# A change to a kernel

A Trainium2 kernel in Tile. Each change is traced through the code before it is run; then its result is given, and at the end why.

## The inputs

From the reference program:

~~~python
kernel_name = 'mk_gnn_resnorm_d1_gnn_r16_4ca5b6'
~~~

The reference program's inputs, by name, type and shape:

~~~text
x: float32 [3125, 768]
src: int32 [53125]
dst: int32 [53125]
edge_type_3: int32 [53125]
L0_gnn_W1: float32 [3, 768, 768]
L0_gnn_q1: float32 [768, 4]
L0_gnn_k1: float32 [768, 4]
L0_gnn_b1: float32 [768]
L0_gnn_W2: float32 [3, 768, 768]
L0_gnn_q2: float32 [768, 1]
L0_gnn_k2: float32 [768, 1]
L0_gnn_b2: float32 [768]
~~~

## The kernel

This version passes the check below. Parts that the changes do not touch are left out, as marked.

~~~python
from bisect import bisect_right
from contextlib import ExitStack
import concourse.bass as bass
import concourse.tile as tile
from concourse import mybir
from concourse._compat import with_exitstack
from concourse.masks import make_identity
F32 = mybir.dt.float32
F32R = mybir.dt.float32r
F16 = mybir.dt.float16
BF = mybir.dt.bfloat16
I32 = mybir.dt.int32
AF = mybir.ActivationFunctionType
ALU = mybir.AluOpType
AX = mybir.AxisListType
ENG = mybir.EngineType
PSUM = bass.MemoryType.PSUM
DRAM = bass.MemoryType.DRAM
P = 128
NEG_SLOPE = 0.2
EPS = 1e-16
LN_EPS = 1e-5
BIG = float(2**100)
NOWHERE = 1 << 13
GRP = 8
class Counted:
    def __init__(self, engine):
        self.engine, self.cycles, self.done = engine, 0, []
    def add(self, i, to, moving):
        n = 1
        for k in to.shape[1:]:
            n *= k
        if moving.dtype == F32:
            n *= 4
            if to.shape[0] <= 32:
                n //= 4
        self.cycles += max(n, 64)
        self.done.append((self.cycles, i.ins.name))
        return i
    def matmul(self, to, weights, moving, **more):
        return self.add(self.engine.matmul(to, weights, moving, **more), to, moving)
    def transpose(self, to, a, unit):
        return self.add(self.engine.transpose(to, a, unit), to, a)
    def before(self, cycles):
        i = bisect_right(self.done, (cycles, "~"))
        return self.done[i - 1][1] if i else None
def _index(ap):
    return bass.IndirectOffsetOnAxis(ap=ap, axis=0)
SL = 17
CAP = SL * P
SLF = 14
FRONT = 256
BACK = CAP + P + 256
WINDOW = ((0,), (0,), (0,), (0, 1), (0, 1), (1,), (1,), (1,), (1, 2), (1, 2), (2,), (2,), (2, 3), (2, 3), (3,), (3,),
          (3,))
NARROW = ((0,), (0, 1), (0, 1), (1, 2), (1, 2), (2,), (2, 3), (3,), (3, 4), (3, 4), (4, 5), (4, 5), (5, 6), (5, 6),
# ... lines 57 to 68 stand in the diff
          "warm": (9, 6),
          "w2": 17.05}
STEPS3 = {"f": -13,
          "marks": -5,
          "q": (-12, -6.4, -3.5, -2),
          "s": (1.9, 2.2, 2.3, 2.4, 5.6, 5.7, 9.5),
          "round": 0.9,
          "r": (16.7, 16.7, 16.72, 17.3, 17.5, 17.6, 17.55, 21.4, 18.96, 21.5),
          "t": (25.6, 25.7, 27.5),
          "d": ((34, 36, 3), (36.4, 39.4, 6), (39.8, 41.2, 3)),
          "y": (41.3, 45, 45.1, 46, 46.1),
          "x": 48}
@with_exitstack
def kernel_body(
    ctx: ExitStack,
    tc: tile.TileContext,
    x: bass.AP,
    x_t: bass.AP,
    w1_t: bass.AP,
    src: bass.AP,
    dst: bass.AP,
    etype: bass.AP,
    layers,
    out: bass.AP,
):
    nc = tc.nc
    N, D = x.shape
    R = layers[0]["W"].shape[0]
    E = src.shape[0]
    NB = (N + P - 1) // P
    NP = NB * P
    DT = D // P
    HALF = D // 2
    l1, l2 = layers
    H1 = l1["H"]
    F1 = D // H1
    EP = 125
    ET = E // EP
    assert EP * ET == E and D % P == 0 and H1 == 4 and l2["H"] == 1 and R == 3
    RW = D + 4
    HW = RW // 2
    EARLY = 6
    GB = NB - 4
    NX = 14
    CW = F1 + 1
    LL = FRONT + E + BACK
    NK = (NB - 1) * SL + SLF
    V, S, G, T = nc.vector, nc.scalar, nc.gpsimd, Counted(nc.tensor)
    OOB = float(1 << 20)
    dram = ctx.enter_context(tc.tile_pool(name="fdram", bufs=1, space=DRAM))
    keep = ctx.enter_context(tc.tile_pool(name="keep", bufs=1))
    first_rows = {0: 0, 1: 1, 2: 2}
    ed_d = dram.tile([4, LL], F32, name="ed_d")
    dr_d = dram.tile([1, LL], BF, name="dr_d")
    tab1 = dram.tile([NP * R, RW], F32, name="ftab1")
    tab2 = dram.tile([NP * R, RW], F32, name="ftab2")
    xb_d = dram.tile([NP + P, D], F32, name="xb_d")
    q1_d = dram.tile([NP + P, H1 * R * 3], BF, name="q1_d")
    w2_d = dram.tile([R * DT * P, 2 * D], F32, name="w2_d")
    ident = keep.tile([P, P], F32, name="fident")
    make_identity(nc, ident)
    row = keep.tile([P, P], F32, name="frow")
    G.iota(row, pattern=[[1, P]], base=0, channel_multiplier=0, allow_small_or_imprecise_dtypes=True)
    col = keep.tile([P, 1], F32, name="fcol")
    G.iota(col, pattern=[[0, 1]], base=0, channel_multiplier=1, allow_small_or_imprecise_dtypes=True)
# ... lines 134 to 155 left out
    PIECES1 = [(0, i * HW, HW) for i in range(4)] + [(1, 0, HW), (1, HW, WB - HW)]
    PIECES2 = [(i * HW, min(HW, 2 * (D + R) - i * HW)) for i in range(4)]
# ... lines 158 to 166 left out
    class Buffers:
# ... lines 168 to 177 left out
        def free(self, *key):
            self.spare.append(self.at.pop(key))
            self.go()
        def go(self):
            while self.waiting and (self.spare or self.waiting[0][0] == "x"):
                kind, i = key = self.waiting.pop(0)
                if kind == "x":
                    x_load(i, share[6 + 2 * i])
                    continue
                self.at[key] = self.spare.pop(0)
                if kind == "W":
# ... lines 189 to 196 left out
    def x_split(b, to):
        xt[b] = to
        raw = xs.pop(b).rearrange("p (t n) -> p t n", t=DT)
        S.copy(to[:, 0], raw)
        V.tensor_sub(to[:, 1], raw, to[:, 0].bitcast(F32))
    def prepare(work, pools, wide, half):
# ... lines 203 to 221 left out
        V.tensor_scalar(dB, di, BIG, None, op0=ALU.mult)
# ... lines 223 to 233 left out
        V.scalar_tensor_tensor(rx, si, float(R), ti, op0=ALU.mult, op1=ALU.add)
# ... lines 235 to 270 left out
    def times(to, a, parts):
        n = 0
        for i, hl in enumerate(parts):
# ... lines 274 to 280 left out
    def weights_kq(buf, work, psum, kqr, kqs, split, piece, rows_out, more):
# ... lines 282 to 290 left out
        def turn(m):
# ... lines 292 to 301 left out
            for c in range(2):
                i = 2 * m + c
                hi, lo = (w[:, :, :F1] for w in heads(t + c, r))
                own = buf["W", i].rearrange("p (h f) -> p h f", h=H1)
                S.copy(hi, own)
                (V if i % 3 == 2 else G).tensor_sub(lo, own, hi.bitcast(F32))
                buf.free("W", i)
            for i in range(2):
# ... lines 310 to 316 left out
                S.copy(to[0], raw)
# ... lines 318 to 322 left out
        def product(m):
            r, t = divmod(2 * m, DT)
            pk = psum.tile([P, 512], F32, name="bank", bufs=2)[:, :2 * P]
            times(pk, kqs, parts.pop(m))
            sm = work.tile([P, 2 * P], F32, name="sm", bufs=2)
            S.copy(sm[:16], pk[:16, :2 * P])
            prod[m] = r, t, sm
        def place(r, t, sm):
# ... lines 331 to 338 left out
            for a, (hi, lo) in ((w[:, :, :H1], [m[:, t:t + 2, o * RW + F1:(o + 1) * RW:CW] for m in weights[k]]),
# ... lines 340 to 342 left out
        def placed(m):
            place(*prod.pop(m))
        warm(STEPS2["warm"][0])
        turn(0)
        turn(1)
        product(0)
        warm(STEPS2["warm"][1])
        turn(2)
        product(1)
        warm(STEPS2["warm"][1])
# ... lines 353 to 358 left out
        for r in range(1, R):
            m = 3 * r
            for j in range(4):
                piece()
                rows_out(1)
                if j < 3:
                    turn(m + j)
# ... lines 366 to 437 left out
    def q_load(b, to):
        a_st[b]["q"] = to
        nc.sync.dma_start(to, a_st[b].pop("at"))
    def feature_rows(t):
        if t < H1:
            return [(0, t * F1, P)]
        o = P - (F1 - P)
        return [(0, (2 * (t - H1)) * F1 + P, F1 - P), (o, (2 * (t - H1) + 1) * F1 + P, F1 - P)]
# ... lines 446 to 469 left out
    def d_row(o, q, b, p, po):
        S.copy(o[:, :HW], po[:, :HW])
        to = tab1[b * P * R:(b + 1) * P * R, :].rearrange("(p r) f -> p r f", r=R)
        nc.sync.dma_start(to[:, p // 2, p % 2 * HW:(p % 2 + 1) * HW], o[:, :HW])
        if p == len(PIECES1) - 1:
            q1s = q.tile([P, H1 * R, 3], BF, name="q1s", bufs=2)
            split3([q1s[:, :, i] for i in range(3)], po[:, HW:HW + H1 * R], q, [P, H1 * R])
            nc.sync.dma_start(q1_d[b * P:(b + 1) * P, :], q1s.rearrange("p k s -> p (k s)"))
    def stretches(rows, at_, a, e):
        i = a
        while i < e:
            c = at_(i) % len(rows)
            k, c = rows[c]
            n = 1
            while i + n < e and rows[at_(i + n) % len(rows)][0] is k and rows[at_(i + n) % len(rows)][1] == c + n:
# ... lines 485 to 487 left out
    def phase1(pre, work, psum, left, due, more):
        st = a_st
# ... lines 490 to 492 left out
        outs = [share[i][:, c * HW:(c + 1) * HW] for i in range(3) for c in range(2)]
        def a_index(b):
            s = st[b]
# ... lines 496 to 500 left out
        def a_index2(b):
            pT = st[b]["pi"]
            c = SL
            V.tensor_scalar(dl[:, b, :], pT[:, c:2 * c], 1.0 / BIG, n_all[:, b:b + 1], op0=ALU.mult,
                            op1=ALU.subtract)
            inv = work.tile([P, SL], F32, name="inv", bufs=2)
            V.tensor_scalar(inv, dl[:, b, :], float(P), OOB, op0=ALU.is_ge, op1=ALU.mult)
# ... lines 508 to 513 left out
        def c_next(b):
            nx, dw = c_st.pop(b)
# ... lines 516 to 519 left out
            V.tensor_scalar(m, nx, 1.0 / BIG, lim, op0=ALU.mult, op1=ALU.min)
            own = work.tile([P, 1], F32, name="own", bufs=2)
            V.tensor_scalar(own, m, BIG, None, op0=ALU.mult)
            V.tensor_scalar(dw[:k], dw[:k], own[:k], 0.0, op0=ALU.is_lt, op1=ALU.add, accum_out=counts[:k, 0:1])
            line = work.tile([32, 32], F32, name="line", bufs=1)
# ... lines 525 to 551 left out
        def a_q(b):
            s = st[b]
# ... lines 554 to 558 left out
        def a_oh(b):
            s = st[b]
# ... lines 561 to 564 left out
        def a_q2(b):
            s = st[b]
# ... lines 567 to 573 left out
        def a_q3(b):
            s = st[b]
# ... lines 576 to 579 left out
            for c in range(2):
                n = min(hs, SL - c * hs)
                V.tensor_tensor(tq[:, c * hs:c * hs + n],
                                pq[:, c, :n * nq].rearrange("p (j h k) -> p j h k", j=n, h=H1),
                                s["oh"][:, c * hs:c * hs + n, None, :].to_broadcast([P, n, H1, R * 3]), op=ALU.mult)
            V.tensor_reduce(pall[:, b], tq, AX.X, ALU.add)
        spare = {NB - 2: dict(name="kq2", bufs=1), NB - 1: dict(name="w2hl", bufs=1)}
        def d_load(b):
            n = {GB + 1: 8, GB + 2: 6}.get(b, 7 if b % 2 else None)
            x_load(b, work.tile([P, D], F32, name="xr", bufs=1) if n is None else share[n])
# ... lines 590 to 612 left out
        def w_split(i):
            w = w2.pop(i)
            r, t = divmod(i, DT)
            if r < WHOLE:
                hl = work.tile([P, 2, D], F32R, name="w2hl", bufs=1)
                S.copy(hl[:, 0, :], w)
                V.tensor_sub(hl[:, 1, :], w, hl[:, 0, :].bitcast(F32))
            for s in range(2):
                j = work.tile([P, D], BF, name="w2j", bufs=1)
                V.scalar_tensor_tensor(j, w, 1.0, kq2[:, s, :], op0=ALU.mult, op1=ALU.mult,
# ... lines 623 to 631 left out
        def when(n, f, *a):
            ev.setdefault(n, []).append((f, a))
# ... lines 634 to 636 left out
        for b in range(NB):
# ... lines 638 to 650 left out
            for n, f in zip(k, (s_load1, q_at, q_load1, a_q, a_oh, a_q2, a_q3)):
# ... lines 652 to 663 left out
        for p, (r, f, n) in enumerate(((0, 0, HW), (0, HW, D - HW), (1, 0, HW), (1, HW, D - HW))):
# ... lines 665 to 667 left out
        for n in range(2, max(max(ev), 6 * NB) + 1):
# ... lines 669 to 673 left out
            while len(due) > (n < 6 * NB - EARLY - 1):
                d_row(outs[len(outs_used) % len(outs)], work, *due.pop(0))
# ... lines 676 to 681 left out
    def phase2(work, psum):
        bias1 = work.tile([P, F1], F32, name="fbias1", bufs=1)
        def bias_load():
            for h in range(H1):
                nc.sync.dma_start(bias1[32 * h:32 * h + 32],
                                  l1["b"][None, h * F1:(h + 1) * F1].to_broadcast([32, F1]))
# ... lines 688 to 697 left out
        st = {}
        blk = {}
# ... lines 700 to 712 left out
            return [(j, WINDOW[j][0]) for j in r] + [(j, WINDOW[j][1]) for j in r if len(WINDOW[j]) > 1]
        def f_load(b, u):
            a, e = part(b, u)
            f = st["f", b, u] = exbuf.tile([H1 * (SL - CUT), 3 * P + 1], F32, name="f", bufs=2)
            nc.sync.dma_start(f[:H1 * (e - a)], at(ed_d, 3, a * P - P - 1, [[P, e - a], [0, H1], [1, 3 * P + 1]],
                                                   start(b, regs)))
        def alpha(b, u):
            if u == 0:
                st["a", b] = work.tile([P, SL, H1], F32, name="a", bufs=2)
            a = st["a", b]
            i, e = (0, CUT + 1) if u == 0 else (CUT + 1, slots(b))
            for i_, e_, g in stretches(ring, lambda j: base(b) + j, i, e):
                key = g.rearrange("p n (h f) -> p n h f", h=H1)[:, :, :, F1]
                V.tensor_add(a[:, i_:e_], pall[:, b, i_:e_], key)
                V.memset(key, 1.0)
            V.scalar_tensor_tensor(als[b % 2][:, 1 + i:1 + e], a[:, i:e], NEG_SLOPE, a[:, i:e], op0=ALU.mult, op1=ALU.max)
        def turn(b, u):
            a, e = part(b, u)
            n = H1 * (e - a)
            pa = st["pa", b, u] = psum.tile([P, 512], F32, name=f"pa{u}", bufs=1)
            for c in range(3):
                T.transpose(pa[:n, c * P:(c + 1) * P],
                            als[b % 2][:, a + c:e + c].rearrange("p j h -> p (j h)"), ident)
        def scan(b, u):
            a, e_ = part(b, u)
            n = H1 * (e_ - a)
            pa, f = st["pa", b, u], st.pop(("f", b, u))[:n]
            F = work.tile([H1 * (SL - CUT), 3 * P], F32, name="F", bufs=1)[:n]
            V.tensor_tensor_scan(F, f[:, 0:3 * P], pa[:n, :3 * P], -3e38, op0=ALU.add, op1=ALU.max)
            B = work.tile([H1 * (SL - CUT), 2 * P], F32, name="B", bufs=1)[:n]
            V.tensor_tensor_scan(B[:, ::-1], f[:, P + 1:3 * P + 1][:, ::-1], F[:, P:3 * P][:, ::-1], -3e38,
                                 op0=ALU.add, op1=ALU.max)
            e = st["e", b, u] = work.tile([H1 * (SL - CUT), P], F32, name="e", bufs=2)[:n]
            V.tensor_sub(e, pa[:n, P:2 * P], B[:, :P])
            S.activation(e, e, AF.Exp)
        def back(b, u):
            e = st.pop(("e", b, u))
            n = e.shape[0]
            T.transpose(st["pa", b, u][:, 3 * P:3 * P + n], e, ident[:n, :n])
        def marks(b):
            o = st["marks", b] = work.tile([P, 24, 32], F32, name="marks", bufs=1)
            n = 0
            for u in range(2):
                at_ = places(b, u)
                i = 0
                while i < len(at_):
                    e, (j, t) = i, at_[i]
                    while e < len(at_) and at_[e] == (j + e - i, t):
                        e += 1
                    V.tensor_tensor(o[:, n + i:n + e, :], row[:, None, 32 * t:32 * t + 32].to_broadcast([P, e - i, 32]),
                                    dl[:, b, j:j + e - i, None].to_broadcast([P, e - i, 32]), op=ALU.is_equal)
                    i = e
                n += len(at_)
        def weigh(b, u):
            a, e_ = part(b, u)
            n = H1 * (e_ - a)
            sel = st["sel", b, u] = work.tile([P, 13, H1, 32], F32, name="sel", bufs=2)
            p = st.pop(("pa", b, u))[:, 3 * P:3 * P + n].rearrange("p (j h) -> p j h", h=H1)
            at_ = places(b, u)
            off = u * len(places(b, 0))
            i = 0
            while i < len(at_):
                e, j = i, at_[i][0]
                while e < len(at_) and at_[e][0] == j + e - i:
                    e += 1
# ... lines 778 to 791 stand in the diff
                    acc[c] = psum.tile([P, 512], F32, name=f"acc{c}", bufs=1)
                last = [x for x in every if x[1] == t][-1]
                for h in range(H1):
                    i_ = T.matmul(acc[c][32 * h:32 * h + 32, t % 2 * CW:(t % 2 + 1) * CW], sel[:, mine.index((j, t)), h, :],
                                  row_at(base(b) + j)[:, h * CW:(h + 1) * CW], start=((j, t) == own[0]),
                                  stop=((j, t) == last), skip_group_check=True)
                    tc.declare_no_dep(i_.ins, landed[b, j], reason="the ones of this slot wait for its rows")
        first_row = work.tile([P, NB], F32, name="first_row", bufs=1)
        moved = work.tile([P, NB], F32, name="moved", bufs=1)
        to2, part2 = (pall[:, c * 7:(c + 1) * 7].rearrange("p b j h -> p (b j h)")[:, :NB * SL].rearrange(
            "p (b j) -> p b j", b=NB) for c in range(2))
        def moves():
            V.tensor_scalar(first_row, n_all[:, :NB], float(R), None, op0=ALU.mult)
            V.tensor_sub(moved[:, 1:], first_row[:, :NB - 1], first_row[:, 1:])
            V.tensor_single_scalar(moved[:, 1:], moved[:, 1:], float(P * R), op=ALU.add)
            V.tensor_copy(to2, ridx)
        def move(b):
            V.tensor_scalar(part2, ridx, first_row[:, b:b + 1], moved[:, b:b + 1], op0=ALU.is_ge, op1=ALU.mult)
            V.tensor_add(to2, to2, part2)
            if b == NB - 1:
# ... lines 812 to 828 stand in the diff
            S.activation(s["ey"], s["y"][:, :, :F1], AF.Exp)
        def busy(n):
            po = banks[0]
            for _ in range(n):
                T.matmul(po[:, :P], ident, ident, start=True, stop=True)
        def turned(s, c):
            for t in range(4):
                T.transpose(s["pt"][:, c, t * P:(t + 1) * P], s["y"][:, t, c * P:(c + 1) * P], ident)
        def high_parts(s, c):
            hT = s["hT"].rearrange("p s t (w i) -> p s t w i", i=32)
            pt = s["pt"][:, c].rearrange("p (w h i) -> p h w i", h=H1, i=32)
            if c == 0:
                S.copy(hT[:, 0, :H1], pt)
                return
            for u in range(2):
                p = slice(64 * u, 64 * u + 64)
                S.copy(hT[p, 0, H1:], pt[p, u::2])
        def low_parts(s, c):
            hT = s["hT"].rearrange("p s t (w i) -> p s t w i", i=32)
            pt = s["pt"][:, c].rearrange("p (w h i) -> p h w i", h=H1, i=32)
            if c == 0:
                V.tensor_sub(hT[:, 1, :H1], pt, hT[:, 0, :H1].bitcast(F32))
                return
            for u in range(2):
                p = slice(64 * u, 64 * u + 64)
                V.tensor_sub(hT[p, 1, H1:], pt[p, u::2], hT[p, 0, H1:].bitcast(F32))
        def e_h(b):
            s = blk[b]
            V.tensor_scalar(s["ey"], s["ey"], 1.0, -1.0, op0=ALU.min, op1=ALU.add)
            y, ey = s["y"], s["ey"]
            V.scalar_tensor_tensor(y[:, :, F1:], y[:, :, P:F1], 0.0, ey[:, :, P:], op0=ALU.max, op1=ALU.add)
            V.scalar_tensor_tensor(y[:, :, :F1], y[:, :, :F1], 0.0, ey, op0=ALU.max, op1=ALU.add)
        def h_row(b):
            s = blk[b]
            s["rows"] = tab2[b * P * R:(b + 1) * P * R, :].rearrange("(n r) f -> n r f", r=R)
            to = s["rows"][:, WHOLE, :D].rearrange("(w i) (h f) -> h i w f", i=32, h=H1)
            for h in range(H1):
                nc.sync.dma_start(to[h], s["y"][32 * h:32 * h + 32, :, :F1])
        def e_t(b):
            s = blk[b]
            s["pt"] = psum.tile([P, 2, 512], F32, name="pt", bufs=1)
            s["hT"] = work.tile([P, 2, DT, P], F32R, name="hT", bufs=2)
            for c in range(2):
                turned(s, c)
        def e_s(b):
            for c in range(2):
                high_parts(blk[b], c)
        def e_s2(b):
            for c in range(2):
                low_parts(blk[b], c)
        def d_products(b):
            s = blk[b]
            hT = s["hT"]
            for p, (f, n) in enumerate(PIECES2):
                po = s["po", p] = banks[p % 2]
                i = 0
                for t in range(DT):
                    for k, w in ((0, 0), (0, 1), (1, 0)):
                        T.matmul(po[:, :n], hT[:, k, t, :], weights[0][w][:, t, f:f + n], start=(i == 0),
                                 stop=(i == 3 * DT - 1))
                        i += 1
                        yield
        def d_part(b):
            s = blk[b]
            if "parts" not in s:
                s["parts"] = d_products(b)
            next(s["parts"])
        def d_row(b, p):
            s = blk[b]
            po = s["po", p]
            r, c = divmod(p, 2)
            n = HW if c == 0 else D + 1 - HW
            S.copy(rows[r][:, c * HW:c * HW + n], po[:, :n])
            if c == 1:
                nc.sync.dma_start(s["rows"][:, r, :], rows[r])
        def d_tail(b, p):
            s = blk[b]
            po = s.pop(("po", p))
            n = D + 1 - HW
            if p == 1:
                t = tails[b % 2]
                V.tensor_copy(t[:, 0:1], po[:, n:n + 1])
                V.tensor_copy(q2f[:, b, 0:2], po[:, n + 1:n + 3])
                nc.sync.dma_start(s["rows"][:, WHOLE, D:], t)
            if p == 3:
                V.tensor_copy(q2f[:, b, 2:3], po[:, n:n + 1])
        ev = []
        def when(k, f, *a):
            ev.append((k, len(ev), f, a))
        when(10, bias_load)
        late = 15
        when(base(late), moves)
        for i in range(NB - 1):
            when(base(late) + STEPS2["move"] + i * (NB - 1 - late) * SL / (NB - 2), move, i + 1)
        when(NK + 1, moved_all)
# ... lines 924 to 945 stand in the diff
            when(base(NB - 1) + STEPS2["w2"] + 0.3 * i, w2_load, i)
        for k, _, f, a in sorted(ev, key=lambda e: e[:2]):
            f(*a)
    def x_load3(b):
        nc.sync.dma_start(xbs[b % len(xbs)], nodes(b, xb_d))
    def phase3(work, psum):
        w2 = w2_rows()
        rows = [w.bitcast(F32).rearrange("p t w -> p (t w)").rearrange("p (n f) -> p n f", f=RW) for w in weights[0]]
        ring = [(t, i) for t in rows for i in range(DT * WA // RW)]
        ring += [(extra, i) for i in range(-(-DT * D // RW), NX)] + [(shared, i) for i in range(len(xbs), 9)]
        spare_rows = work.tile([P, 4, RW], F32, name="spare_rows", bufs=1)
        ring += [(spare_rows, i) for i in range(4)]
        als = [work.tile([P, SL + 3], F32, name=f"al2_{i}", bufs=1) for i in range(2)]
        for t in als:
            V.memset(t, 0.0)
        blk = {b: {} for b in range(NB)}
        st = {}
        stored = []
        landed = {}
        one = work.tile([P, P], F32, name="one", bufs=1)
        V.memset(one, 1.0)
        def places(b):
            w = [list(x) for x in NARROW[:slots(b)]]
            w[-1] += range(w[-1][-1] + 1, 8)
            return [(j, x[0]) for j, x in enumerate(w)] + [(j, t) for j, x in enumerate(w) for t in x[1:]]
        def runs(b):
            o = places(b)
            a = 0
            while a < len(o):
                e, (j, t) = a, o[a]
                while e < len(o) and o[e] == (j + e - a, t):
                    e += 1
                yield a, e, j, t
                a = e
        def turns(b):
            o = [[x for x in sorted(places(b)) if x[1] // 2 == t] for t in range(4)]
            return [[x[i] for x in o if i < len(x)] for i in range(max(map(len, o)))]
        def row_at(k):
            t, i = ring[k % len(ring)]
            return t[:, i, :]
        near = work.tile([P, NB, SL], F32, name="near", bufs=1)
        V.tensor_single_scalar(near, dl, 255.0, op=ALU.min)
        whole = work.tile([P, 2, NB, SL], F32, name="whole", bufs=1)
        V.tensor_scalar(whole[:, 0], rel, float(WHOLE), 256.0, op0=ALU.is_equal, op1=ALU.mult)
        V.tensor_scalar(whole[:, 1], whole[:, 0], -1.0, 256.0, op0=ALU.mult, op1=ALU.add)
        for u in range(2):
            V.tensor_add(whole[:, u], whole[:, u], near)
        n_places = max(len(places(b)) for b in range(2))
        code = work.tile([P, NB, n_places], F32, name="code", bufs=1)
        for g, b in ((slice(0, 1), 0), (slice(1, NB), 1)):
            for a, e, j, t in runs(b):
                V.tensor_single_scalar(code[:, g, a:e], whole[:, t % 2, g, j:j + e - a], -16.0 * t, op=ALU.add)
        wide = [min(x[0], 6) for x in NARROW]
        asked = work.tile([P, NB, SL], F32, name="asked", bufs=1)
        V.scalar_tensor_tensor(asked, rel, 256.0, near, op0=ALU.mult, op1=ALU.add)
        for j in range(SL):
            if wide[j]:
                V.tensor_single_scalar(asked[:, :, j], asked[:, :, j], -16.0 * wide[j], op=ALU.add)
        span = 32 + 16 * (8 - wide[SLF - 1] - 2)
        node = work.tile([P, R, span], F32, name="node", bufs=1)
        for r in range(R):
            V.tensor_single_scalar(node[:, r], row[:, :span], 256.0 * r, op=ALU.add)
        bank = psum.tile([P, 512], F32, name="bc", bufs=1)
        wanted = bank[:, 448:480]
# ... lines 1010 to 1014 left out
        V.tensor_single_scalar(hi, hi, 16, op=ALU.bitwise_and)
# ... lines 1016 to 1041 left out
        def a_q3(b, a, e):
# ... lines 1043 to 1046 left out
            for j in range(a, e):
# ... lines 1048 to 1050 left out
                V.scalar_tensor_tensor(junk, node[:, :, :n], asked[:, b, j:j + 1], q[:, :, n0:n0 + n],
                                       op0=ALU.is_equal, op1=ALU.mult, accum_out=s["qe"][:, j:j + 1])
        def a_alpha(b):
# ... lines 1054 to 1060 left out
            V.scalar_tensor_tensor(al[:, 1:SL + 1], a, NEG_SLOPE, a, op0=ALU.mult, op1=ALU.max)
# ... lines 1062 to 1081 left out
        def marks(b):
            n = len(places(b))
            o = blk[b]["marks"] = work.tile([P, 32, 32], F32, name="marks", bufs=2)
            V.tensor_tensor(o[:, :n], wanted[:, None, :].to_broadcast([P, n, 32]),
                            code[:, b, :n, None].to_broadcast([P, n, 32]), op=ALU.is_equal)
        def weigh(b):
            o = blk[b]["marks"]
            p = blk[b]["pa"][:, 3 * P:3 * P + SL]
            at_ = places(b)
            a = 0
            while a < len(at_):
                e, j = a, at_[a][0]
                while e < len(at_) and at_[e][0] == j + e - a:
                    e += 1
                u = o[:, a:e]
                V.tensor_tensor(u, u, p[:, j:j + e - a, None].to_broadcast([P, e - a, 32]), op=ALU.mult)
                a = e
        def sums(b, i):
            s = blk[b]
            if i == 0:
                s["acc"] = [psum.tile([P, 2, 512], F32, name=f"acc{u}", bufs=1) for u in range(2)]
            at_ = places(b)
            for o in turns(b)[i:i + 1]:
                for c in range(2):
                    for j, w in o:
                        u = w % 2
                        t = w // 2
                        own = [x for x in sorted(at_) if x[1] == w]
                        m = T.matmul(s["acc"][u][32 * t:32 * t + 32, c, :HALF + 2 * c], s["marks"][:, at_.index((j, w)), :],
                                     row_at(base(b) + j)[:, c * HALF:][:, :HALF + 2 * c], start=((j, w) == own[0]),
                                     stop=((j, w) == own[-1]))
                        tc.declare_no_dep(m.ins, landed[b, j], reason="the scores of this slot wait for its rows")
        def r_own(b, c):
# ... lines 1115 to 1117 left out
            S.activation(s["A"][:, c], s["acc"][0][:, c, :HALF], AF.Identity, scale=half[:, 1:2])
        def r_other(b, c):
            s = blk[b]
            V.scalar_tensor_tensor(s["A"][:, c], s["acc"][1][:, c, :HALF], half[:, 0:1], s["A"][:, c],
                                   op0=ALU.mult, op1=ALU.add)
        def r_zc(b):
            s = blk[b]
            s["z"] = work.tile([P, 2], F32, name="z", bufs=2)
            for u in range(2):
                V.tensor_copy(s["z"][:, u:u + 1], s["acc"][u][:, 1, HALF + 1:HALF + 2])
# ... lines 1128 to 1131 left out
        def r_z2(b):
            s = blk[b]
            z = s["zz"] = work.tile([P, 2], F32, name="zz", bufs=2)
            V.tensor_scalar(z[:, 0:1], bank[:, 384:385], EPS, None, op0=ALU.add)
            V.scalar_tensor_tensor(z[:, 1:2], z[:, 0:1], LN_EPS, z[:, 0:1], op0=ALU.mult, op1=ALU.mult)
# ... lines 1137 to 1139 left out
        def r_plus(b, u):
            y = blk[b]["y"].rearrange("p (c f) -> p c f", c=2)
            V.scalar_tensor_tensor(y, blk[b]["acc"][u][:, :, :HALF], half[:, u:u + 1], y, op0=ALU.mult, op1=ALU.add)
# ... lines 1143 to 1150 left out
        def r_high(b, c):
# ... lines 1152 to 1155 left out
            S.copy(halves(s["AT"][:, f]), halves(s["pt"][:, f])[:, :, ::-1, :])
        def d_part(b):
# ... lines 1158 to 1169 left out
        def windows():
            lim = work.tile([P, 2, SL], F32, name="lim", bufs=1)
            for j in range(SL):
                assert {w // 2 for w in NARROW[j]} <= set(WINDOW[j])
# ... lines 1174 to 1190 left out
        def e_y(b):
            s = blk[b]
            V.tensor_add(s["y"], s["D"][:, :D], s["y"])
        def e_n(b):
# ... lines 1195 to 1201 left out
            s["sd"] = work.tile([P, 1], F32, name="sd", bufs=2)
            V.tensor_add(s["sd"], s["mv"][:, 1:2], s["zz"][:, 1:2])
        def e_sd(b):
            sd = blk[b]["sd"]
            S.activation(sd, sd, AF.Sqrt)
# ... lines 1207 to 1210 left out
        def e_low(b):
            s = blk[b]
            sd = s["sd"]
            V.reciprocal(sd, sd)
            s["low"] = work.tile([P, 1], F32, name="low", bufs=2)
            V.scalar_tensor_tensor(s["low"], s["mv"][:, 0:1], -1.0, sd, op0=ALU.mult, op1=ALU.mult)
        def e_out(b):
            s = blk[b]
            y = s["y"]
            if b < NB - 1:
                S.activation(y, y, AF.Identity, bias=s["low"], scale=s["sd"])
            else:
                S.activation(y[:, :HALF], y[:, :HALF], AF.Identity, bias=s["low"], scale=s["sd"])
                V.tensor_scalar(y[:, HALF:], y[:, HALF:], s["sd"], s["low"], op0=ALU.mult, op1=ALU.add)
# ... lines 1225 to 1236 left out
        def when(k, f, *a):
            ev.append((k, len(ev), f, a))
        for b in range(NB):
            e = base(b) + slots(b)
            t = STEPS3
            for i, (k, f, m) in enumerate(zip(t["q"], (a_q, a_q2, a_q3, a_q3), ((), (), (0, 9), (9, SL)))):
                when(max(e + k, 0.05 + 0.05 * i + 1.5 * b), f, b, *m)
            when(max(e + t["f"], 0.2 + 1.5 * b), f_load, b)
            when(max(e + t["marks"], 0.5 + 1.5 * b), marks, b)
            for k, f in zip(t["s"], (a_alpha, a_turn, a_scan, a_exp, a_back, weigh)):
                when(e + k, f, b)
            for i in range(8):
                when(e + t["s"][6] + i * t["round"], sums, b, i)
            for k, f, *c in zip(t["r"], (r_own, r_own, r_zc, r_z, r_z2, r_x, r_other, r_other, r_plus, r_plus),
                                (0, 1, (), (), (), (), 0, 1, 1, 0)):
                when(e + k, f, b, *(x for x in c if x != ()))
            for c in range(2):
                for k, f in zip(t["t"], (r_turn, r_high)):
                    when(e + k + c * 0.01, f, b, c)
            n = 0
            for i, o, m in t["d"]:
                for j in range(m):
                    when(e + i + (o - i) * j / m, d_part, b)
                    n += 1
            assert n == 2 * DT
            for k, f in zip(t["y"], (e_y, e_n, e_sd, e_low, e_out)):
# ... lines 1263 to 1267 left out
        for k, _, f, a in sorted(ev, key=lambda e: e[:2]):
            f(*a)
    with tc.manual_schedule():
        with tc.tile_pool(name="share", bufs=1) as pool:
# ... lines 1272 to 1276 left out
            with tc.tile_pool(name="wbuf", bufs=1) as wbuf:
                weights[0] = [wbuf.tile([P, DT, WA], F32R, name=f"wa{s}") for s in "HL"]
                with tc.tile_pool(name="wrest", bufs=1) as wrest, tc.tile_pool(name="pre", bufs=1) as pre:
# ... lines 1280 to 1295 left out
                    ) as psum:
# ... lines 1297 to 1302 left out
                        outs = [share[i][:, c * HW:(c + 1) * HW] for i in (6, 8) for c in range(2)]
                        shown = []
                        def rows_out(n):
                            while len(due) > n:
                                d_row(outs[len(shown) % 4], work, *due.pop(0))
# ... lines 1308 to 1317 left out
                with tc.tile_pool(name="exbuf", bufs=1) as exbuf:
                    extra = exbuf.tile([P, NX, RW], F32, name="extra")
                    with tc.tile_pool(name="work2", bufs=1) as work, tc.tile_pool(
                        name="psum2", bufs=1, space=PSUM
                    ) as psum:
# ... lines 1323 to 1338 left out
):
# ... lines 1340 to 1349 left out
    assert EP * ET == E and D % P == 0
    NS = (E + NB * P) // P + 1
    NSP = (NS + GRP - 1) // GRP * GRP
    GG, GJ = 17, 25
    assert GG * GJ == ET
    dram = ctx.enter_context(tc.tile_pool(name="dram", bufs=1, space=DRAM))
    const = ctx.enter_context(tc.tile_pool(name="const", bufs=1))
# ... lines 1357 to 1369 left out
    first = const.tile([P, NS], F32, name="first")
# ... lines 1371 to 1373 left out
    def load_weights(ly):
        H = ly["H"]
# ... lines 1376 to 1386 left out
    def attention_weights(ly, w, kq, work, psum):
        H = ly["H"]
        for r in range(R):
            for t in range(DT):
                wT = work.tile([P, DT, P], F32, name="wT")
                for g in range(2):
# ... lines 1393 to 1395 left out
                    nc.scalar.copy(wT[:, 3 * g:3 * g + 3, :].rearrange("p a b -> p (a b)"), pt[:, :3 * P])
# ... lines 1397 to 1400 left out
                nc.scalar.copy(w[:, t, r, :, HALF:HALF + H], pk[:, :2 * H].rearrange("p (s h) -> p s h", s=2))
    def table_rows(ly, work):
        H = ly["H"]
# ... lines 1404 to 1408 left out
    def dense(ly, block, w, rows, tab, qtab, work, psum, before=None):
        H = ly["H"]
        F = D // H
        CW = HALF + H
        RW = D + 2 * H
# ... lines 1414 to 1416 left out
        for b in range(NB):
# ... lines 1418 to 1420 left out
            xb = ahead.pop(0)
            xT = work.tile([P, DT, P], F32, name="xT", bufs=2)
            for g in range(2):
# ... lines 1424 to 1426 left out
                nc.scalar.copy(xT[:, 3 * g:3 * g + 3, :].rearrange("p a b -> p (a b)"), pt[:, :3 * P])
            qt = work.tile([P, R, 4], F32, name="qt", bufs=2)
            for r in range(R):
                o = rows[n_rows % 3]
                n_rows += 1
                for c in range(2):
# ... lines 1433 to 1442 left out
                    nc.scalar.copy(to, feats)
                    if c == 0:
                        nc.scalar.copy(o[:, RW - H:RW], po[:, HALF:CW])
                    else:
                        got = po[:, HALF:CW]
                        nc.scalar.copy(qt[:, r, :], got if H == 4 else got.to_broadcast([P, 4]))
                nc.sync.dma_start(tab[r * NP + b * P:r * NP + (b + 1) * P, :], o)
            nc.sync.dma_start(qtab.rearrange("(r n) h -> n r h", r=R)[b * P:(b + 1) * P], qt)
    def count_edges(prep):
# ... lines 1452 to 1461 left out
        blk = prep.tile([EP, ET], I32, name="blk")
        nc.vector.tensor_single_scalar(blk, dsti, 7, op=ALU.logical_shift_right)
        erec = prep.tile([EP, ET, 4], I32, name="erec")
        nc.vector.memset(erec[:, :, 3:4], 0)
        nc.vector.scalar_tensor_tensor(erec[:, :, 0], eti, float(NP), srci, op0=ALU.mult, op1=ALU.add)
        nc.vector.scalar_tensor_tensor(erec[:, :, 1], eti, float(NP), dsti, op0=ALU.mult, op1=ALU.add)
        nc.vector.scalar_tensor_tensor(erec[:, :, 2], blk, -float(P), dsti, op0=ALU.mult, op1=ALU.add)
# ... lines 1469 to 1486 left out
    def place_edges(prep, psum, erec, oh, s, cnt, below, ones):
# ... lines 1488 to 1500 left out
        nc.vector.tensor_scalar(base, start[:EP, :NB], float(P), -1.0, op0=ALU.mult, op1=ALU.add)
# ... lines 1502 to 1513 left out
        nc.vector.scalar_tensor_tensor(to, lo, float(NS), hi, op0=ALU.mult, op1=ALU.add)
# ... lines 1515 to 1529 left out
        nc.vector.memset(first, 0.0)
        nc.vector.memset(last, 0.0)
        for b in range(NB):
            at, end = start[:, b:b + 1], start[:, b + 1:b + 2]
            nc.vector.scalar_tensor_tensor(sb, ks, at, sb, op0=ALU.is_ge, op1=ALU.add)
            nc.vector.scalar_tensor_tensor(first, ks, at, first, op0=ALU.is_equal, op1=ALU.add)
            nc.vector.scalar_tensor_tensor(last, ks1, end, last, op0=ALU.is_equal, op1=ALU.add)
        nc.vector.tensor_scalar(first, first, -4.0 * BIG, None, op0=ALU.mult)
        nc.vector.tensor_scalar(last, last, -float(NOWHERE), float(NOWHERE), op0=ALU.mult, op1=ALU.add)
        nc.vector.scalar_tensor_tensor(last, sb, float(P), last, op0=ALU.mult, op1=ALU.add)
        nc.vector.tensor_scalar(dest, last, col, None, op0=ALU.add)
        return scattered
    def read_slots(prep, psum, scattered):
        i = nc.gpsimd.dma_start(rec, rec_d.rearrange("(p k) c -> p k c", k=NS))
        whole = mybir.DependencyInfo(mybir.DependencyClass.Sync, mybir.DependencyReason.DATA)
        for j in scattered:
            tc.add_manual_dep(i.ins, j.name, whole, reason="every record is in place")
# ... lines 1547 to 1557 left out
    def edges(ly, tab, qtab, agg, work, psum):
        H = ly["H"]
        F = D // H
        RW = D + 2 * H
        AW = D + H if H > 1 else RW
        m_old = work.tile([P, H], F32, name="m", bufs=6)
        nc.vector.memset(m_old, 0.0)
        acc = work.tile([P, AW], F32, name="acc", bufs=5)
        nc.vector.memset(acc, 0.0)
        state = {"m": m_old, "acc": acc}
        st = {}
        def load(k):
            if k % GRP == 0:
                st["drow"] = work.tile([P, GRP, P], BF, name="drow", bufs=3)
                nc.sync.dma_start(st["drow"], drow_d[k:k + GRP, :][None, :, :].to_broadcast([P, GRP, P]))
# ... lines 1573 to 1576 left out
            st[k] = {"g": g, "q": q, "drow": st["drow"][:, k % GRP, :]}
        def scores(k):
            s = st[k]
            al = work.tile([P, H], F32, name="al", bufs=7)
            nc.vector.tensor_add(al, s["g"][:, RW - H:RW], s["q"][:, :H])
            nc.vector.scalar_tensor_tensor(al, al, NEG_SLOPE, al, op0=ALU.mult, op1=ALU.max)
# ... lines 1583 to 1585 left out
            nc.vector.tensor_scalar(pen, s["drow"], col, -BIG, op0=ALU.not_equal, op1=ALU.mult)
            sel = work.tile([P, P], F32, name="sel", bufs=7)
            nc.vector.tensor_scalar(sel, row, dl[:, k:k + 1], None, op0=ALU.is_equal)
            s.update(al=al, sT=sT, pen=pen, sel=sel)
        def by_node(k):
            s = st[k]
# ... lines 1592 to 1598 left out
        def maxima(k):
            s = st[k]
# ... lines 1601 to 1603 left out
            f = first[:, k:k + 1]
# ... lines 1605 to 1611 left out
        def by_edge(k):
            s = st[k]
# ... lines 1614 to 1616 left out
        def weights(k):
            s = st[k]
# ... lines 1619 to 1623 left out
            for h in range(H):
                nc.scalar.activation(sw[:, h, :], s["sel"], AF.Copy, scale=p[:, h:h + 1])
            s.update(sw=sw)
        def sums(k):
            s = st[k]
            po = psum.tile([P, 2, 512], F32, name="po", bufs=2)
            if H == 1:
                c = RW // 2
                for i in range(2):
                    nc.tensor.matmul(po[:, i, :c], s["sw"][:, 0, :], s["g"][:, i * c:(i + 1) * c],
                                     start=True, stop=True)
            else:
                c = F + 1
                for h in range(H):
                    j = h % 2
                    nc.tensor.matmul(po[:, h // 2, j * c:(j + 1) * c], s["sw"][:, h, :],
                                     s["g"][:, h * c:(h + 1) * c], start=(j == 0), stop=(j == 1),
                                     skip_group_check=True)
            s.update(po=po)
        def gather_up(k):
            s = st[k]
            acc = work.tile([P, AW], F32, name="acc", bufs=5)
            old = state["acc"]
            if H == 1:
                nc.vector.scalar_tensor_tensor(
                    acc.rearrange("p (c f) -> p c f", c=2), old.rearrange("p (c f) -> p c f", c=2), s["sc"],
                    s["po"][:, :, :AW // 2], op0=ALU.mult, op1=ALU.add)
            else:
                c = F + 1
                for h in range(H):
                    nc.vector.scalar_tensor_tensor(
                        acc[:, h * c:(h + 1) * c], old[:, h * c:(h + 1) * c], s["sc"][:, h:h + 1],
                        s["po"][:, h // 2, (h % 2) * c:(h % 2 + 1) * c], op0=ALU.mult, op1=ALU.add)
            state["acc"] = acc
            s.update(acc=acc)
        def store(k):
            i = nc.gpsimd.indirect_dma_start(out=agg, out_offset=_index(dest[:, k:k + 1]), in_=st.pop(k)["acc"],
                                             in_offset=None, bounds_check=NP - 1, oob_is_err=False)
            if k < NS - stages[-1][1]:
                tc.declare_no_dep(i.ins, group=ly["name"], reason="each block is stored once")
            tc.add_to_no_dep_group(ly["name"], i.ins)
        stages = [(load, 0), (scores, 3), (by_node, 4), (maxima, 5), (by_edge, 6), (weights, 7), (sums, 8),
# ... lines 1666 to 1671 left out
    def per_node(ly, n, a, plus, work):
        H = ly["H"]
        F = D // H
        rz = work.tile([P, H], F32, name="rz", bufs=3)
        a3 = a[:, :H * (F + 1)].rearrange("p (h f) -> p h f", h=H)
        nc.vector.tensor_scalar(rz[:n], a3[:n, :, F], EPS, None, op0=ALU.add)
        nc.vector.reciprocal(rz[:n], rz[:n])
        y = work.tile([P, D], F32, name="y", bufs=3)
        for h in range(H):
            f = slice(h * F, (h + 1) * F)
            nc.vector.scalar_tensor_tensor(y[:n, f], a3[:n, h, :F], rz[:n, h:h + 1], plus[:n, f],
                                           op0=ALU.mult, op1=ALU.add)
# ... lines 1684 to 1689 left out
    def tables(n, ly):
        RW = D + 2 * ly["H"]
        AW = D + ly["H"] if ly["H"] > 1 else RW
# ... lines 1693 to 1697 left out
    with tc.tile_pool(name="prep", bufs=1) as prep, tc.tile_pool(name="dwork", bufs=2) as work, tc.tile_pool(
        name="dpsum", bufs=2, space=PSUM
    ) as psum:
        tail = prep.tile([P, D], F32, name="tail")
        nc.vector.memset(tail, 0.0)
        def x_block(b):
            n = min(P, N - b * P)
            t = work.tile([P, D], F32, name="xb", bufs=4) if n == P else tail
# ... lines 1706 to 1715 left out
    with tc.tile_pool(name="ework", bufs=2) as work, tc.tile_pool(name="epsum", bufs=2, space=PSUM) as psum:
        w2, kq2 = load_weights(l2)
        edges(l1, tab1, qtab1, agg1, work, psum)
    with tc.tile_pool(name="dwork2", bufs=2) as work, tc.tile_pool(name="dpsum2", bufs=2, space=PSUM) as psum:
        bias1 = spread_bias(l1, work)
        def h_block(b):
# ... lines 1722 to 1724 left out
            y = per_node(l1, n, a, bias1, work)
# ... lines 1726 to 1736 left out
    with tc.tile_pool(name="ework2", bufs=2) as work, tc.tile_pool(name="epsum2", bufs=2, space=PSUM) as psum:
        edges(l2, tab2, qtab2, agg2, work, psum)
    with tc.tile_pool(name="fwork", bufs=3) as work:
        bias2 = spread_bias(l2, work)
        for b in range(NB):
# ... lines 1742 to 1753 left out
            sd = work.tile([P, 1], F32, name="sd")
            nc.vector.tensor_scalar(sd[:n], mv[:n, 1:2], LN_EPS, None, op0=ALU.add)
            nc.scalar.activation(sd[:n], sd[:n], AF.Sqrt)
            nc.vector.reciprocal(sd[:n], sd[:n])
            low = work.tile([P, 1], F32, name="low")
            nc.vector.scalar_tensor_tensor(low[:n], mv[:n, 0:1], -1.0, sd[:n], op0=ALU.mult, op1=ALU.mult)
            o = work.tile([P, D], F32, name="o")
            nc.scalar.activation(o[:n], y[:n], AF.Identity, bias=low[:n], scale=sd[:n])
            nc.scalar.dma_start(out[b * P:b * P + n, :], o[:n])
_INS = ["x", "src", "dst", "edge_type_3"] + [f"L0_gnn_{n}{i}" for i in (1, 2) for n in ("W", "q", "k", "b")]
def kernel(**inputs):
# ... lines 1765 to 1776 left out
    for name in _INS + list(laid):
        a = _np.ascontiguousarray(laid[name] if name in laid else inputs[name])
        arrays[f"in_{name}_dram"] = a
        args[name] = nc.dram_tensor(f"in_{name}_dram", a.shape, _mybir.dt.from_np(a.dtype), kind="ExternalInput").ap()
    o = nc.dram_tensor("out_0_dram", tuple(inputs["x"].shape), F32, kind="ExternalOutput").ap()
    layers = [
        {**{n: args[f"L0_gnn_{n}{i}"] for n in ("W", "q", "k", "b")}, "H": int(inputs[f"L0_gnn_q{i}"].shape[1]),
         "name": f"sums{i}"}
# ... lines 1785 to 1796 left out
~~~

## The check

Each version is built for the chip and then run in the instruction-level simulator with its race detector on. The run must end, and the outputs must be finite and agree with the reference within bounds. A version can fail by a data race, a semaphore race, a deadlock, NaN or inf, wrong values, a read of memory that it has not written, or a refusal by the build. The simulator fills memory that was never written with NaN and refuses most reads of bytes that still belong to an earlier tile. Tile gives a tile its slot at its first write; tiles of one tag take their slots in the order in which the code first writes them, while other ready work may be reordered; a deadlock over slots is found when the kernel is built.

## Change 1, to the kernel above

~~~diff
--- before.py
+++ after.py
@@ -57,12 +57,16 @@
           (6, 7), (6, 7), (7,))
 WHOLE = 2
 CUT = 8
-STEPS2 = {"first": (8.4, 9, 9.05, 11.3, 11.35, 17.4),
-          "second": (16.35, 17.5, 17.55, 19.8, 19.85, 25.9),
+ORDER2 = ((8.5, "sd" * 8 + "t" + "sd" * 5 + "d" * 5 + "b" + "d" * 18),
+          (17.4, "sd" * 7 + "t" + "sd" * 3 + "d" * 10 + "b" + "d" * 16))
+STEP2 = 0.09
+LATER2 = 8
+def keys2(kind):
+    return [[k + STEP2 * i for i, c in enumerate(o) if c == kind] for k, o in ORDER2]
+STEPS2 = {"alpha": (8.4, 16.35),
           "f": (-4, 5),
-          "marks": 3,
-          "h": (26.1, 26.15, 34.6, 34.7, 38.7, 38.8, 38.85),
-          "d": ((43.2, 45.2, 20), (45.5, 47, 16), (51.7, 53.7, 20), (54, 55.5, 16)),
+          "marks": 3.6,
+          "h": (25.95, 28.42, 28.45, 34.6, 34.7, 38.8, 38.85, 38.9),
           "copy": 0.1,
           "tail": 1,
           "move": 3.3,
@@ -778,14 +782,14 @@
                 V.tensor_tensor(sel[:, i:e], st["marks", b][:, off + i:off + e, None, :].to_broadcast([P, e - i, H1, 32]),
                                 p[:, j - a:j - a + e - i, :, None].to_broadcast([P, e - i, H1, 32]), op=ALU.mult)
                 i = e
-        def sums(b, u):
-            if u == 0:
+        def sums(b, u, n):
+            if u == 0 and n == 0:
                 blk[b] = {"acc": [None, None]}
             acc = blk[b]["acc"]
             every = sorted(places(b, 0)) + sorted(places(b, 1))
             mine = places(b, u)
-            sel = st.pop(("sel", b, u))
-            for j, t in sorted(mine):
+            sel = st["sel", b, u]
+            for j, t in sorted(mine)[n:n + 1]:
                 c = t // 2
                 own = [x for x in every if x[1] // 2 == c]
                 if (j, t) == own[0]:
@@ -812,17 +816,17 @@
                 V.tensor_scalar(rfirst, to2[:, :len(first_rows)], NP * R - 1, None, op0=ALU.min)
         def moved_all():
             V.tensor_copy(ridx, to2)
-        def e_y(b):
-            s = blk[b]
-            acc = [a[:, :HW].rearrange("p (w f) -> p w f", w=2) for a in s["acc"]]
-            rz = work.tile([P, 2, 2], F32, name="rz", bufs=2)
-            for c in range(2):
-                V.tensor_scalar(rz[:, c], acc[c][:, :, F1], EPS, None, op0=ALU.add)
+        def e_y(b, c):
+            s = blk[b]
+            acc = s["acc"][c][:, :HW].rearrange("p (w f) -> p w f", w=2)
+            rz = work.tile([P, 2], F32, name="rz", bufs=2)
+            V.tensor_scalar(rz, acc[:, :, F1], EPS, None, op0=ALU.add)
             V.reciprocal(rz, rz)
-            y = s["y"] = work.tile([P, 4, 2 * P], F32, name="y", bufs=1)
-            for w in range(4):
-                V.scalar_tensor_tensor(y[:, w, :F1], acc[w // 2][:, w % 2, :F1], rz[:, w // 2, w % 2:w % 2 + 1],
-                                       bias1, op0=ALU.mult, op1=ALU.add)
+            if c == 0:
+                s["y"] = work.tile([P, 4, 2 * P], F32, name="y", bufs=1)
+            for w in range(2):
+                V.scalar_tensor_tensor(s["y"][:, 2 * c + w, :F1], acc[:, w, :F1], rz[:, w:w + 1], bias1, op0=ALU.mult,
+                                       op1=ALU.add)
         def e_x(b):
             s = blk[b]
             s["ey"] = work.tile([P, 4, F1], F32, name="ey", bufs=1)
@@ -924,22 +928,22 @@
         for b in range(NB):
             at_0 = base(b + 1) - SL
             when(max(at_0 + STEPS2["marks"], 0.5), marks, b)
-            for u, name in enumerate(("first", "second")):
+            for u in range(2):
                 when(max(at_0 + STEPS2["f"][u], 0.1 + 0.1 * u), f_load, b, u)
-                for d, f in zip(STEPS2[name], (alpha, turn, scan, back, weigh, sums)):
-                    when(max(at_0 + d, d) if b == 0 and u == 0 and f is not sums else at_0 + d, f, b, u)
-            for d, f in zip(STEPS2["h"], (e_y, e_x, e_h, h_row, e_t, e_s, e_s2)):
-                when(at_0 + d, f, b)
-            n = 0
-            for i, (a, e, m) in enumerate(STEPS2["d"]):
-                for j in range(m):
-                    when(at_0 + a + (e - a) * j / m, d_part, b)
-                    n += 1
-                    for p in range(4):
-                        if n == 18 * (p + 1):
-                            when(at_0 + a + (e - a) * j / m + STEPS2["copy"], d_row, b, p)
-                            when(at_0 + a + (e - a) * j / m + STEPS2["tail"], d_tail, b, p)
-            assert n == 72
+                turn_at, back_at = (keys2(c)[u][0] for c in "tb")
+                for d, f in ((STEPS2["alpha"][u], alpha), (turn_at, turn), (turn_at + 0.01, scan), (back_at, back),
+                             (back_at + 0.01, weigh)):
+                    when(max(at_0 + d, d) if b == 0 and u == 0 else at_0 + d, f, b, u)
+                for n, d in enumerate(keys2("s")[1 - u]):
+                    when(at_0 + d + SL * u, sums, b, u, n)
+            for d, (f, *c) in zip(STEPS2["h"], ((e_y, 0), (e_y, 1), (e_x,), (e_h,), (h_row,), (e_t,), (e_s,), (e_s2,))):
+                when(at_0 + d, f, b, *c)
+            at_ = [k + 2 * SL + SL * i for i in range(2) for h in keys2("d") for k in h][LATER2:LATER2 + 72]
+            for n, k in enumerate(at_):
+                when(at_0 + k, d_part, b)
+                if n % 18 == 17:
+                    when(at_0 + k + STEPS2["copy"], d_row, b, n // 18)
+                    when(at_0 + k + STEPS2["tail"], d_tail, b, n // 18)
         ev += [(k, -1, gather, (k,)) for k in range(NK)]
         ev += [(NK + 12, len(ev) + b, x_load3, (b,)) for b in range(len(xbs))]
         for i in range(D // 64):
~~~

### Trace

1. The diff, hunk by hunk.
 - Hunk 1: `ORDER2`, `STEP2`, `LATER2` and `keys2` are new. `STEPS2` loses "first", "second" and "d", gains "alpha", moves "marks" from 3 to 3.6, and has eight "h" keys.
 - Hunk 2: `sums(b, u, n)` emits one place per call. `sel` is read from `st` without a pop. Tags `acc0`, `acc1`.
 - Hunk 3: `e_y(b, c)` handles one accumulator per call. `rz` shrinks to [P, 2] with bufs=2; `y` is made when c is 0.
 - Hunk 4: the event list takes turn, back, sums and `d_part` keys from `keys2`. This touches `pa0`, `pa1`, `sel`, `marks`, `f`, `e`, `hT`, `pt`, `banks[0]`, `banks[1]`, and indirectly the gather ring.

2. Counts. The first string has 8+5 = 13 s and 8+5+5+18 = 36 d. The second has 7+3 = 10 s and 7+3+10+16 = 36 d. `keys2("s")[1 - u]` gives u=0 ten calls and u=1 thirteen. With the cut at `CUT = 8`, `WINDOW[0..7]` has two double entries (3 and 4), so 10 places. `WINDOW[8..16]` has doubles at 8, 9, 12 and 13, so 9+4 = 13. Every place is issued. A 14-slot block has 6+4 = 10 places in u=1, and the slices `[n:n + 1]` for n = 10..12 are empty, so those calls emit nothing. `part` is left out, but `H1 * (SL - CUT)` rows and `sel`'s 13 agree with these figures.

3. Times relative to `at_0`.
 - u=0: alpha 8.4, turn 8.5+16·0.09 = 9.94, scan 9.95, back at position 32 = 11.38, weigh 11.39, sums 17.4 to 19.11.
 - u=1: alpha 16.35, turn 18.66, scan 18.67, back 20.19, weigh 20.20, sums 25.5 to 27.75.
 Each producer precedes its consumer.

4. Which block is short? `code` is built separately for b=0, and `at_0 = base(b + 1) - SL`, so block 0 has 14 slots and `at_0` = -3. For u=0 there, `max(at_0 + d, d)` keeps alpha 8.4, scan 9.95 and weigh 11.39. Its sums begin at 14.4. For u=1: alpha 13.35 (gather 13 is at 13), weigh 17.2, sums from 22.5. All ordered.

5. Slots that could be waited for by their own later reader.
 - `marks`, bufs=1: block b+1 writes at 20.6, while `weigh(b, 1)` last reads at 20.20. For blocks 0 and 1, 17.6 against 17.2. The old key 3 would have failed; 3.6 closes it.
 - `f`, bufs=2: the third tile is `f_load(1, 0)` at 14-4 = 10.0, and `scan(0, 0)` is at 9.95. It closes by 0.05. Later blocks have 13 against 9.95; the second halves have 22 against 18.67.
 - `sel`, bufs=2: `weigh(b+1, 0)` at 28.39 reuses the u=0 tile last read at 19.11; `weigh(b+1, 1)` at 37.2 reuses one last read at 27.75. The missing pop only leaves a dictionary entry; no read comes after reuse.
 - `pa0` lives 9.94 to 11.39 and `pa1` 18.66 to 20.20, each returning 17 later.

6. Does `e_y(b, 0)` read `acc0` too early? Sorted u=1 places begin (8,1), (8,2), (9,1), (9,2), at 25.5, 25.68, 25.86, 26.04. The last with t//2 = 0 is (9,1) at 25.86. `e_y(b, 0)` is at 25.95, after it. `acc1` is allocated at (8,2) and finished at 27.75; `e_y(b, 1)` is at 28.42. Reuse: `acc0` is restarted at 34.4, after 25.95. `acc1` is restarted at 42.68, after 28.42. `blk[b]` is created only at u=0, n=0, the first call of the block.

7. Accumulation flags. `start=((j, t) == own[0])` is true once per bank for each of the four h quadrants. The second t shares the bank in disjoint columns and runs without start, so its clear bits cause an overwrite and then addition. That is the Trainium skill's first idiom for two groups in one bank and quadrant (PSUM page). Intervening d products and transposes go to other banks.

8. `e_y` operands. `acc[:, :HW]` splits as 2×193, since `CW = F1 + 1` and HW = 2·CW. `rz` gets both columns before the reciprocal. `scalar_tensor_tensor` has one PSUM input, an SBUF scalar and SBUF `bias1`. `y[:, 0:2]` is written at 25.95 and `y[:, 2:4]` at 28.42, before `e_x` at 28.45. `y`, bufs=1, is last read by `e_t` at 38.8 and reallocated at 42.95. `ey` is made at 28.45, read at 34.6 and remade at 45.45.

9. The d schedule. The 144 keys are ascending; `[8:80]` gives 72. First: 34+8.5+18·0.09 = 44.12, after `e_s2` at 38.9. Last: 51+8.5+15·0.09 = 60.85. Block b+1 begins at 61.12, so blocks do not overlap. `hT`, bufs=2: tile b+2 is written at 72.85, after 60.85. `pt` is used 38.8 to 38.9.

10. Bank turns under the products.
 - p=0, bank 0: ends 46.1, row copy 46.2, tail 47.1.
 - p=1, bank 1: starts 46.19, ends 52.84, copy 52.94, tail 53.84.
 - p=2, bank 0: starts 53.02, after 47.1; ends 54.73, tail 55.73.
 - p=3, bank 1: starts 54.82, after 53.84; ends 60.85, copy 60.95, tail 61.85.
 - Next block's p=0 on bank 0 starts at 61.12, after 55.73; its p=1 starts at 63.19, after 61.85.
 No product overwrites a bank before its tail has been issued. `s["rows"]` exists since 34.7.

11. Ring rows: could a gather be issued before a sum that reads the old row? The ring's length is left out. Longest distance from gather key to sum: u=0 slot 0, 17.4, the same as before; u=1 slot 8, 25.68-8 = 17.68, previously 17.9. Slot 9 gives 17.04. Every distance has the same or smaller bound on the next whole key, so a ring long enough before is still long enough.

12. Loads for phase 3. `x_load3` is at `NK + 12`; the last block has `at_0` = NK-17, so its last sum is at NK+10.75, before it. `w2_load` starts at `at_0`+17.05 with step 0.3. Phase 3's ring starts `extra` at row 6, which suggests w2 occupies rows 0 to 5. Old u=0 sums were all at 17.4 and now reach 19.11. Could a load now precede one? The body of `w2_load` is left out. If loads fill rows in order, row s starts near 17.05+0.6s; for the passing code a last-block slot j sits at s ≥ j+1, giving at least 17.65+0.6j against at most 18.48 for j=4 and 17.4+0.18j below j=4. If each load touches every row, no last-block row could lie there before either. Within the printed lines nothing breaks.

13. Names. Nested functions assign their own `at_`, `c`, `n`; `at` stays separate. `(f, *c)` unpacks one-element tuples. The removed keys have no printed reader.

14. Forecast: a pass. The riskiest new access is `e_y(b, 0)` reading `acc0` while slots are still being summed; the order 25.86 before 25.95 closes it. The remaining doubt is the unseen ring and `w2_load`.

Verdict before the run: it passes the check (chance of passing: 86 in 100).

### Result

The version passed the check. It also gave the right result on a Trainium2 chip.

## Why change 1 passed

A near version deadlocked:

~~~text
DeadlockException: Deadlock detected!
Tile marks_6453 (needed by I-6454, InstTensorTensor from kernel.py::766) is waiting for a slot of tag 'marks' (without tag= or offset=, a tile's tag is its name) of pool 'work2' (bufs=1); all of that tag's slots are held by marks_6312.
Tile f_6572 (needed by I-6573, InstDMACopy from kernel.py::721) is waiting for a slot of tag 'f' (without tag= or offset=, a tile's tag is its name) of pool 'exbuf' (bufs=2); all of that tag's slots are held by f_6371, f_6473.
If the tiles on a line above must be live at the same time, raise bufs= for their tag or give some of them another tag.
  line 1791, in kernel: with _tile.TileContext(nc) as tc:
~~~

From that version to this one:

~~~diff
--- before.py
+++ after.py
@@ -66,5 +66,5 @@
 STEPS2 = {"alpha": (8.4, 16.35),
           "f": (-4, 5),
-          "marks": 3,
+          "marks": 3.6,
           "h": (25.95, 28.42, 28.45, 34.6, 34.7, 38.8, 38.85, 38.9),
           "copy": 0.1,
~~~

The change moves the second `weigh` of a block later: its old key in "second" was 19.85, and now `back_at + 0.01` is 17.4 + 31·0.09 + 0.01 = 20.20. `marks` has one slot (`bufs=1`), and the next block's `marks` runs 17 keys after this block's. With key 3 that is 20.0, before the 20.20 reader; with `"marks": 3.6` it is 20.6, after it. For blocks 0 and 1 the pairs are 17.0 against 17.2 and 17.6 against 17.2, taking block 0 as the short one.

The near version's message shows this: `marks_6453`, needed by an InstTensorTensor, waits for the slot held by `marks_6312`. Likely the old tile's last readers are the multiplies in `weigh(b, 1)`, which are issued after the new `marks` write on the same Vector queue, so the slot cannot be freed. The `f` line is likely a follow-on: the scans that would free `f_6371` and `f_6473` stand behind the blocked Vector work. The rule, one slot reused only after its last reader, fits the message. The earlier kernel could keep key 3, because 19.85 came before 20.0.

The other moved order holds: the last `acc0` sum is at 25.86 and `e_y(b, 0)` at 25.95.

The trace in hindsight. The forecast was right, and step 5 decided it: "The old key 3 would have failed; 3.6 closes it" is what the near version's message shows. Step 12 has one false number: "17.4+0.18j below j=4". Slot 3 also has place (3,1), at position 4, so its last sum is at 17.4 + 4·0.18 = 18.12, not 17.94. Against its own load estimate of 17.65 + 0.6·3 = 19.45 the conclusion stands. That estimate rests on a guess about `w2_load`, whose body is left out; step 11 rests on a ring length that is left out, and step 4 on block 0 being the short block. The pass settles these doubts for this version. Step 11 also has a false sentence, "Every distance has the same or smaller bound on the next whole key": slot 3 goes from 17.4 - 3 = 14.4 to 18.12 - 3 = 15.12, and slot 16 from 25.9 - 16 = 9.9 to 27.75 - 16 = 11.75. For a ring of one length only the longest distance counts, and that falls from 17.9 to 17.68, so the conclusion of step 11 stands.

To carry over. When a reschedule moves the last reader of a one-slot tile to a later key, compare that key with the next block's first write of the tag; here 20.20 had to come before 17 plus the `marks` key.
